# A change to a kernel

A Trainium2 kernel in raw Bass. Each change is traced through the code before it is run; then its result is given, and at the end why.

## The inputs

From the reference program:

~~~python
kernel_name = 'mk_rec_standalone_d1_rec_r8_6f8892'
~~~

The reference program's inputs, by name, type and shape:

~~~text
r_num_feat1: float32 [2048]
r_num_feat2: float32 [2048]
r_score: float32 [2048]
r_user_id: int32 [2048]
r_cand_item_id: int32 [2048]
r_cand_item_cat: int32 [2048]
r_exp_item_id: int32 [2048, 200]
r_exp_item_cat: int32 [2048, 200]
r_ipv_item_id: int32 [2048, 200]
r_ipv_item_cat: int32 [2048, 200]
L0_rec_emb_item_id: float32 [12500, 64]
L0_rec_emb_item_cat: float32 [1000, 32]
L0_rec_emb_user: float32 [12500, 32]
L0_rec_att_w1: float32 [384, 96]
L0_rec_att_b1: float32 [96]
L0_rec_att_w2: float32 [96, 1]
L0_rec_att_b2: float32 [1]
L0_rec_fc1_w: float32 [322, 200]
L0_rec_fc1_b: float32 [200]
L0_rec_bn1_g: float32 [200]
L0_rec_bn1_b: float32 [200]
L0_rec_bn1_m: float32 [200]
L0_rec_bn1_v: float32 [200]
L0_rec_fc2_w: float32 [200, 80]
L0_rec_fc2_b: float32 [80]
L0_rec_bn2_g: float32 [80]
L0_rec_bn2_b: float32 [80]
L0_rec_bn2_m: float32 [80]
L0_rec_bn2_v: float32 [80]
L0_rec_fc3_w: float32 [80, 1]
L0_rec_fc3_b: float32 [1]
~~~

## The kernel

This version passes the check below. Lines that stand in the diff are not repeated here, as marked.

~~~python
import concourse.bass as bass
from concourse import mybir
from contextlib import ExitStack
B, L = 2048, 200
D_ID, D_CAT, D_USER = 64, 32, 32
D = D_ID + D_CAT
H1, H2 = 200, 80
BN_EPS = 1e-5
P = 128
SEQS = 2
GB = 16
QUARTERS = P // (SEQS * GB)
LQ = L // QUARTERS
SQ = SEQS * QUARTERS
GROUPS = B // GB
ROW = SEQS * L
TB = 4
BATCHES = [(a, min(TB, LQ - a)) for a in range(0, LQ, TB)]
# ... lines 19 to 26 stand in the diff
          emb_id, emb_cat, emb_user, att_w1, att_b1, att_w2, att_b2,
          fc1_w, fc1_b, bn1_g, bn1_b, bn1_m, bn1_v, fc2_w, fc2_b, bn2_g, bn2_b, bn2_m, bn2_v,
# ... lines 29 to 35 stand in the diff
            return ctx.enter_context(nc.sbuf_tensor(name, shape, dt))
        def pb(name, shape):
            return ctx.enter_context(nc.psum_tensor(name, shape, f32))
# ... lines 39 to 74 stand in the diff
        lane_w = sb("lane_w", [P, LQ])
# ... lines 76 to 84 stand in the diff
        fc3_bias = sb("fc3_bias", [P, 1])
        bn1 = sb("bn1", [H1C, 5, 2])
# ... lines 87 to 106 stand in the diff
        att_ready = sem("att_ready")
        candT_put = sem("candT_put")
        candT_taken = sem("candT_taken")
        tgt_put = sem("tgt_put")
        tgt_taken = sem("tgt_taken")
        idx_loaded = [sem(f"idx_loaded{u}") for u in range(2)]
        idx_step = sem("idx_step")
        idx_ready = sem("idx_ready")
        gathered = [[sem(f"gathered{u}_{j}") for j in range(NB)] for u in range(2)]
        tp_put = sem("tp_put")
        tp_taken = sem("tp_taken")
        w_row_ready = sem("w_row_ready")
        hid_put = sem("hid_put")
        hid_ready = sem("hid_ready")
        logit_add = sem("logit_add")
        logit_ready = sem("logit_ready")
        max_ready = sem("max_ready")
        exp_ready = sem("exp_ready")
        inv_ready = sem("inv_ready")
        prob_ready = sem("prob_ready")
        spread_put = sem("spread_put")
        lane_w_ready = sem("lane_w_ready")
        chunk_weighted = sem("chunk_weighted")
        chunk_pooled = sem("chunk_pooled")
        pooled_ready = sem("pooled_ready")
        pool_put = sem("pool_put")
        poolT_ready = sem("poolT_ready")
        bn_step = sem("bn_step")
        bn_sqrt = sem("bn_sqrt")
        bn_ready = sem("bn_ready")
        h1_put = sem("h1_put")
        h1_ready = sem("h1_ready")
        h2_put = sem("h2_put")
        h2_ready = sem("h2_ready")
        y_put = sem("y_put")
        fin_exp_in = sem("fin_exp_in")
        fin_exp = sem("fin_exp")
        fin_step = sem("fin_step")
        out_stored = sem("out_stored")
        block = ctx.enter_context(nc.Block())
        def groups(eng, body):
            body(0, 0, 0)
            body(1, 1, 0)
            with eng.Fori(1, GROUPS // 2) as t:
                body(2 * t, 0, t)
                body(2 * t + 1, 1, t)
            body(GROUPS, 0, GROUPS // 2)
        @block.sync
        def _(sp):
            def col(v):
                return v.rearrange("(n a) -> n a", a=1)
            sp.dma_start(idx_small[:, 0, :], cand_id.rearrange("(p c) -> p c", c=CH)).then_inc(small_loaded, 16)
# ... lines 159 to 176 stand in the diff
            sp.dma_start(fc3_bias[:, :], fc3_b.rearrange("(a n) -> a n", a=1).to_broadcast([P, 1])).then_inc(mlp_loaded, 16)
            sp.dma_start(score_s[:, :], score.rearrange("(p c) -> p c", c=CH)).then_inc(mlp_loaded, 16)
            for n, v in enumerate((fc1_b, bn1_g, bn1_b, bn1_m, bn1_v)):
                for c in range(2):
# ... lines 181 to 191 stand in the diff
        MLP_LOADS = 16 * (9 + 10 + 5)
        @block.gpsimd
        def _(pool):
            def gather(dst, table, at):
# ... lines 196 to 207 stand in the diff
                gather(cand_rows[:, c, D_ID:D], emb_cat, idx_fixed[:, 1, c:c + 1]).then_inc(small_gathered, 16)
                gather(user_rows[:, c, :], emb_user, idx_fixed[:, 2, c:c + 1]).then_inc(small_gathered, 16)
            def body(g, u, t):
                if isinstance(g, int) and g >= GROUPS:
# ... lines 212 to 217 stand in the diff
                    if chunks > need and not (isinstance(g, int) and g < 2):
                        pool.wait_ge(chunk_pooled, NC * (g - 2) + chunks)
# ... lines 220 to 230 stand in the diff
                k = c // TB
                if k >= 2:
                    pe.wait_ge(candT_taken, k - 1)
                for i in range(TB):
                    last = nc.tensor.transpose(tp[k % 2][0:D, i, :], cand_rows[:, c + i, :], ident[:, :])
                last.then_inc(candT_put, 1)
            for c in range(0, CH, TB):
                k = (CH + c) // TB
                pe.wait_ge(candT_taken, k - 1)
                for i in range(TB):
                    last = nc.tensor.transpose(tp[k % 2][0:D_USER, i, :], user_rows[:, c + i, :], ident[:, :])
                last.then_inc(candT_put, 1)
            pe.wait_ge(att_ready, 1)
            pe.wait_ge(candT_taken, CH // TB)
            for k in range(B // NT):
                if k >= 2:
                    pe.wait_ge(tgt_taken, k - 1)
                nc.tensor.matmul(hp[k % 2][0:D, :], w_tgt[:, :], candT[:, k * NT:(k + 1) * NT],
                                 start=True, stop=True).then_inc(tgt_put, 1)
            pe.wait_ge(candT_taken, 2 * CH // TB)
            pe.wait_ge(tgt_taken, B // NT)
            def body(g, u, t):
                first = isinstance(g, int) and g == 0
                last_one = isinstance(g, int) and g == GROUPS
                v = 1 - u
                if not first:
                    b = g - 1
                    pe.wait_ge(w_row_ready, b + 1)
                    pe.wait_ge(tp_taken, NB * (b + 1))
                    for i in range(GB + 1):
# ... lines 261 to 281 stand in the diff
                def gather_pooled():
# ... lines 283 to 297 stand in the diff
                            last = nc.tensor.transpose(tile[0:D, i, :], rows[u][:, a + i, :], ident[:, :])
                        last.then_inc(tp_put, 1)
                elif not first:
                    spread_weights()
                if not first:
                    gather_pooled()
            groups(pe, body)
            pe.wait_ge(mlp_loaded, MLP_LOADS)
            pe.wait_ge(poolT_ready, GROUPS)
            for k in range(B // NT):
                s = slice(k * NT, (k + 1) * NT)
                for c in range(2):
# ... lines 310 to 316 stand in the diff
                    last.then_inc(h1_put, 1)
                pe.wait_ge(h1_ready, 2 * (k + 1))
                if k:
                    pe.wait_ge(h2_ready, k)
                for c in range(2):
                    last = nc.tensor.matmul(lp[0:H2, :], fc2_s[:, c, :], h1T[:, c, :], start=(c == 0), stop=(c == 1))
                last.then_inc(h2_put, 1)
            pe.wait_ge(h2_ready, B // NT)
            for c in range(CH):
                last = nc.tensor.matmul(sp_m[:, c:c + 1], h2T[:, c::CH], fc3_s[:, :], start=True, stop=True)
            last.then_inc(y_put, 1)
        @block.scalar
        def _(act):
            for k in range(2 * CH // TB):
                act.wait_ge(candT_put, k + 1)
                w, dst = (D, candT) if k < CH // TB else (D_USER, userT)
                c = k * TB % CH
                act.activation(dst[:, :].rearrange("d (p c) -> d c p", c=CH)[:, c:c + TB, :],
                               tp[k % 2][0:w, :, :], ACT.Copy).then_inc(candT_taken, 1)
            act.wait_ge(att_loaded, 64)
            for k in range(B // NT):
                act.wait_ge(tgt_put, k + 1)
                act.activation(tgtT[:, k * NT:(k + 1) * NT], hp[k % 2][0:D, :], ACT.Identity,
                               bias=b1[:, :]).then_inc(tgt_taken, 1)
            act.wait_ge(tgt_taken, B // NT)
            def body(g, u, t):
                first = isinstance(g, int) and g == 0
                last_one = isinstance(g, int) and g == GROUPS
                b = g - 1
                if not first:
                    for i in range(GB):
                        act.wait_ge(hid_put, GB * b + i + 1)
                        if not (isinstance(b, int) and b == 0 and i < 2):
# ... lines 350 to 382 stand in the diff
            act.activation(bn1_w[:, 1, :], bn1_w[:, 0, :], ACT.Sqrt).then_inc(bn_sqrt, 1)
            act.activation(bn2_w[:, 1, :], bn2_w[:, 0, :], ACT.Sqrt).then_inc(bn_sqrt, 1)
            act.wait_ge(bn_ready, 1)
            for k in range(B // NT):
                for c in range(2):
                    act.wait_ge(h1_put, 2 * k + c + 1)
                    if k:
                        act.wait_ge(h2_put, k)
                    act.activation(h1T[:, c, :], hp[c][0:H1C, :], ACT.Relu, bias=bn1_w[:, 5, c:c + 1],
                                   scale=bn1_w[:, 3, c:c + 1]).then_inc(h1_ready, 1)
                act.wait_ge(h2_put, k + 1)
                act.activation(h2T[:, k * NT:(k + 1) * NT], lp[0:H2, :], ACT.Relu, bias=bn2_w[:, 5, :],
                               scale=bn2_w[:, 3, :]).then_inc(h2_ready, 1)
            act.wait_ge(fin_exp_in, 1)
            act.activation(fin[:, 1, :], fin[:, 0, :], ACT.Exp, scale=-1.0).then_inc(fin_exp, 1)
        @block.vector
        def _(dve):
            steps = [0]
            def link(ins, s=setup_step):
                steps[0] += 1
                ins.then_inc(s, 1)
                dve.wait_ge(s, steps[0])
            dve.wait_ge(small_loaded, 48)
            sizes = (N_ID, N_CAT, N_USER)
            for n, size in enumerate(sizes):
                last = nc.vector.tensor_scalar(idx_neg[:, n, :], idx_small[:, n, :], 0.0, float(size), ALU.is_lt, ALU.mult)
            link(last)
            link(nc.vector.tensor_tensor(idx_wrapped[:, :, :], idx_small[:, :, :], idx_neg[:, :, :], ALU.add))
            for n, size in enumerate(sizes):
# ... lines 412 to 437 stand in the diff
            nc.vector.tensor_tensor(w_tgt[:, :], w1_abcd[:, 1, :], w1_abcd[:, 2, :], ALU.subtract).then_inc(att_ready, 1)
            dve.wait_ge(att_ready, 1)
            dve.wait_ge(candT_taken, CH // TB)
            def body(g, u, t):
                first = isinstance(g, int) and g == 0
# ... lines 443 to 484 stand in the diff
                    nc.vector.tensor_reduce(pooled[:, :], partial[:, :, :].rearrange("p c d -> p d c"), AX,
                                            ALU.add).then_inc(pooled_ready, 1)
            body(0, 0, 0)
            body(1, 1, 0)
            with dve.Fori(1, GROUPS // 2 - 1) as t:
                body(2 * t, 0, t)
                body(2 * t + 1, 1, t)
            body(GROUPS - 2, 0, GROUPS // 2 - 1)
            body(GROUPS - 1, 1, GROUPS // 2 - 1)
            body(GROUPS, 0, GROUPS // 2)
            dve.wait_ge(mlp_loaded, MLP_LOADS)
            for src, w in ((bn1, bn1_w), (bn2, bn2_w)):
                last = nc.vector.tensor_scalar(w[:, 0, :], src[:, 4, :], BN_EPS, None, ALU.add)
            last.then_inc(bn_step, 1)
            dve.wait_ge(bn_sqrt, 2)
            steps[0] = 1
            for src, w in ((bn1, bn1_w), (bn2, bn2_w)):
                link(nc.vector.reciprocal(w[:, 2, :], w[:, 1, :]), bn_step)
                link(nc.vector.tensor_tensor(w[:, 3, :], w[:, 2, :], src[:, 1, :], ALU.mult), bn_step)
                link(nc.vector.tensor_tensor(w[:, 4, :], src[:, 0, :], src[:, 3, :], ALU.subtract), bn_step)
                link(nc.vector.tensor_tensor(w[:, 2, :], w[:, 4, :], w[:, 3, :], ALU.mult), bn_step)
                link(nc.vector.tensor_tensor(w[:, 5, :], w[:, 2, :], src[:, 2, :], ALU.add), bn_step)
            nc.vector.memset(fin[:, 7, :], 0.0).then_inc(bn_ready, 1)
            dve.wait_ge(bn_ready, 1)
            dve.wait_ge(y_put, 1)
            nc.vector.tensor_scalar(fin[:, 0, :], sp_m[:, 0:CH], fc3_bias[:, :], None, ALU.add).then_inc(fin_exp_in, 1)
            dve.wait_ge(fin_exp, 1)
            steps[0] = 0
            link(nc.vector.tensor_scalar(fin[:, 2, :], fin[:, 1, :], 1e-37, 1e37, ALU.max, ALU.min), fin_step)
            link(nc.vector.tensor_scalar(fin[:, 3, :], score_s[:, :], -1.0, 1.0, ALU.mult, ALU.add), fin_step)
            link(nc.vector.tensor_tensor(fin[:, 4, :], fin[:, 2, :], fin[:, 3, :], ALU.mult), fin_step)
            link(nc.vector.tensor_tensor(fin[:, 5, :], fin[:, 4, :], score_s[:, :], ALU.add), fin_step)
            link(nc.vector.reciprocal(fin[:, 6, :], fin[:, 5, :]), fin_step)
            nc.vector.tensor_tensor(fin[:, 7, :], fin[:, 6, :], score_s[:, :], ALU.mult).then_inc(fin_step, 1)
def kernel(**inputs):
    import numpy as np
    import concourse.bacc as bacc
    from concourse.bass_utils import run_bass_kernel_spmd
    def lanes(exp, ipv):
        x = np.stack([np.asarray(exp), np.asarray(ipv)]).reshape(SEQS, GROUPS, GB, QUARTERS, LQ)
        return x.transpose(1, 0, 3, 2, 4).reshape(GROUPS * P, LQ)
# ... lines 526 to 532 stand in the diff
        given[n] = inputs["L0_rec_" + n]
    arrays, args = {}, []
    for n, a in given.items():
        a = np.ascontiguousarray(a)
        arrays[f"in_{n}"] = a
        args.append(nc.dram_tensor(f"in_{n}", a.shape, mybir.dt.from_np(a.dtype), kind="ExternalInput").ap())
    args.append(nc.dram_tensor("out_0", (B, 1), mybir.dt.float32, kind="ExternalOutput").ap())
    build(nc, *args)
    r = run_bass_kernel_spmd(nc, [arrays], core_ids=[0])
    return r.results[0]["out_0"]
~~~

## The check

Each version is built for the chip and then run in the instruction-level simulator with its race detector on. The run must end, and the outputs must be finite and agree with the reference within bounds. A version can fail by a data race, a semaphore race, a deadlock, NaN or inf, wrong values, a read of memory that it has not written, or a refusal by the build. The simulator fills memory that was never written with NaN and refuses most reads of bytes that still belong to an earlier tile.

## Change 1, to the kernel above

~~~diff
--- before.py
+++ after.py
@@ -19,8 +19,17 @@
 NB = len(BATCHES)
 LC = 10
 NC = LQ // LC
+POOL_AFTER = {5: 0, 7: 1, 9: 2, 11: 3, 12: 4}
+PARTS = 3
+TBLOCK = 2
+OB = 3
+OBLOCKS = [BATCHES[m:m + TBLOCK] for m in range(0, NB, TBLOCK)]
+NO = len(OBLOCKS)
+AHEAD = 2
+LH = L // 2
+PIECES = 8
 CH = B // P
-EARLY = 4
+EARLY = 3
 H1C = H1 // 2
 NT = 512
 def build(nc, feat1, feat2, score, user_id, cand_id, cand_cat, seq_id, seq_cat,
@@ -29,7 +38,13 @@
           fc3_w, fc3_b, out):
     f32, i32 = mybir.dt.float32, mybir.dt.int32
     ALU, ACT, AX = mybir.AluOpType, mybir.ActivationFunctionType, mybir.AxisListType.X
+    bf16, f16 = mybir.dt.bfloat16, mybir.dt.float16
     N_ID, N_CAT, N_USER = emb_id.shape[0], emb_cat.shape[0], emb_user.shape[0]
+    CC = -(-N_CAT // P)
+    FULL = N_CAT // P
+    assert N_CAT <= 2048
+    PW = B * SQ * LQ // (PIECES * P)
+    cat_fixed = nc.dram_tensor("cat_fixed", (GROUPS, LQ * P), f16, kind="Internal").ap()
     ctx = ExitStack()
     with ctx:
         def sb(name, shape, dt=f32):
@@ -39,36 +54,48 @@
         def sem(name):
             return ctx.enter_context(nc.semaphore(name))
         ident = sb("ident", [P, P])
-        spread = sb("spread", [GB, SQ, P])
+        shift = sb("shift", [GB, 2 * P - GB])
         gather_lanes = sb("gather_lanes", [P, SEQS * GB])
         w1_abcd = sb("w1_abcd", [D, 4, D])
         w_seq = sb("w_seq", [D, D])
         w_tgt = sb("w_tgt", [D, D])
         b1 = sb("b1", [D, 1])
         w2 = sb("w2", [D, 1])
-        w2_cols = sb("w2_cols", [D, GB, GB])
         b2 = sb("b2", [GB, 1])
         idx_small = sb("idx_small", [P, 3, CH], i32)
         idx_neg = sb("idx_neg", [P, 3, CH])
         idx_wrapped = sb("idx_wrapped", [P, 3, CH])
         idx_fixed = sb("idx_fixed", [P, 3, CH], i32)
-        cand_rows = sb("cand_rows", [P, CH, D])
-        user_rows = sb("user_rows", [P, CH, D_USER])
         candT = sb("candT", [D, B])
         tgtT = sb("tgtT", [D, B])
-        userT = sb("userT", [D_USER, B])
-        poolT = sb("poolT", [D, SEQS, B])
-        idx_raw = [sb(f"idx_raw{u}", [P, 2, LQ], i32) for u in range(2)]
-        grp_neg = sb("grp_neg", [P, 2, LQ])
-        grp_wrapped = sb("grp_wrapped", [P, 2, LQ])
-        idx = [sb(f"idx{u}", [P, 2, LQ], i32) for u in range(2)]
+        smallT = sb("smallT", [D_USER + 2, B])
+        userT = smallT[0:D_USER, :]
+        late = sb("late", [P, SEQS * B])
+        poolT = late[0:D, :].rearrange("d (s b) -> d s b", s=SEQS)
+        assert 5 * PW <= SEQS * B
+        cat_raw = [late[:, n * PW:(n + 1) * PW].bitcast(i32) for n in range(2)]
+        cat_neg = late[:, 2 * PW:3 * PW]
+        cat_wrapped = late[:, 3 * PW:4 * PW]
+        cat_ok = [late[:, 4 * PW + n * PW // 2:4 * PW + (n + 1) * PW // 2].bitcast(f16) for n in range(2)]
+        table_row = sb("table_row", [P, CC])
+        table_row_i = sb("table_row_i", [P, CC], i32)
+        cat_parts = sb("cat_parts", [P, CC, PARTS, D_CAT], bf16)
+        cat_of = [sb(f"cat_of{u}", [P, LQ * P], f16) for u in range(2)]
+        onehot = [sb(f"onehot{n}", [P, CC, TBLOCK * TB * P], bf16) for n in range(OB)]
+        idx_raw = [sb(f"idx_raw{u}", [P, LQ], i32) for u in range(2)]
+        grp_neg = sb("grp_neg", [P, LQ])
+        grp_wrapped = sb("grp_wrapped", [P, LQ])
+        idx = [sb(f"idx{u}", [P, LQ], i32) for u in range(2)]
         rows = [sb(f"rows{u}", [P, LQ, D]) for u in range(2)]
-        seqT = [sb(f"seqT{u}", [D, GB, SQ, LQ]) for u in range(2)]
-        w_row = [sb(f"w_row{u}", [D, GB, D]) for u in range(2)]
+        cand_rows = rows[1][:, 0:CH, :]
+        user_rows = rows[1][:, CH:2 * CH, 0:D_USER]
+        cat_table = rows[1][:, 2 * CH:2 * CH + CC, 0:D_CAT]
+        cat_left = [rows[1][:, 2 * CH:2 * CH + CC, (1 + n) * D_CAT:(2 + n) * D_CAT] for n in range(2)]
+        seqT = sb("seqT", [D, GB, SQ, LQ])
+        w_row = sb("w_row", [D, GB, D])
         hid = [sb(f"hid{u}", [D, ROW]) for u in range(2)]
-        logit = sb("logit", [GB, SEQS, L])
         neg_max = sb("neg_max", [GB, SEQS])
-        expd = sb("expd", [GB, SEQS, L])
+        logitT = sb("logitT", [LH, ROW // LH * GB])
         exp_sum = sb("exp_sum", [GB, SEQS])
         inv_sum = sb("inv_sum", [GB, SEQS])
         prob = sb("prob", [GB, SEQS, L])
@@ -76,9 +103,7 @@
         weighted = sb("weighted", [P, LC, D])
         partial = sb("partial", [P, NC, D])
         pooled = sb("pooled", [P, D])
-        featT = sb("featT", [2, B])
-        fc1_f = sb("fc1_f", [2, H1])
-        fc1_u = sb("fc1_u", [D_USER, H1])
+        fc1_s = sb("fc1_s", [D_USER + 2, H1])
         fc1_x = sb("fc1_x", [D, 3, H1])
         fc2_s = sb("fc2_s", [H1C, 2, H2])
         fc3_s = sb("fc3_s", [H2, 1])
@@ -87,20 +112,35 @@
         bn2 = sb("bn2", [H2, 5, 1])
         bn1_w = sb("bn1_w", [H1C, 6, 2])
         bn2_w = sb("bn2_w", [H2, 6, 1])
-        h1T = sb("h1T", [H1C, 2, NT])
-        h2T = sb("h2T", [H2, B])
+        h1T = rows[0][0:H1C, :, :].rearrange("p l d -> p (l d)")[:, 0:2 * NT].rearrange("p (c n) -> p c n", c=2)
+        h2T = tgtT[0:H2, :]
         score_s = sb("score_s", [P, CH])
         fin = sb("fin", [P, 8, CH])
         tp = [pb(f"tp{u}", [P, TB, P]) for u in range(2)]
         hp = [pb(f"hp{u}", [P, 512]) for u in range(2)]
         lp = pb("lp", [P, 512])
-        sp_w = pb("sp_w", [P, 512])
-        sp_p = pb("sp_p", [P, 512])
-        sp_m = pb("sp_m", [P, 512])
+        cp = [pb(f"cp{u}", [P, 512]) for u in range(2)]
+        misc = pb("misc", [P, 512])
+        sp_w, sp_p, sp_m = misc[:, 0:LQ], misc[0:D, 64:64 + SEQS * GB], misc[:, 96:96 + CH]
+        lt = misc[0:LH, 128:128 + ROW // LH * GB]
         consts_made = sem("consts_made")
         att_loaded = sem("att_loaded")
         mlp_loaded = sem("mlp_loaded")
         small_loaded = sem("small_loaded")
+        cat_raw_loaded = [sem(f"cat_raw_loaded{n}") for n in range(2)]
+        cat_step = sem("cat_step")
+        cat_piece_ready = sem("cat_piece_ready")
+        cat_stored = [sem(f"cat_stored{n}") for n in range(PIECES)]
+        table_loaded = sem("table_loaded")
+        table_cleared = sem("table_cleared")
+        rows_numbered = sem("rows_numbered")
+        table_ready = sem("table_ready")
+        cat_spread = [sem(f"cat_spread{u}") for u in range(2)]
+        onehot_ready = sem("onehot_ready")
+        cat_put = sem("cat_put")
+        cat_taken = sem("cat_taken")
+        lt_taken = sem("lt_taken")
+        logits_put = sem("logits_put")
         small_fixed = sem("small_fixed")
         small_gathered = sem("small_gathered")
         setup_step = sem("setup_step")
@@ -159,18 +199,38 @@
             sp.dma_start(idx_small[:, 1, :], cand_cat.rearrange("(p c) -> p c", c=CH)).then_inc(small_loaded, 16)
             sp.dma_start(idx_small[:, 2, :], user_id.rearrange("(p c) -> p c", c=CH)).then_inc(small_loaded, 16)
             def load_idx(g, u):
-                sp.dma_start(idx_raw[u][:, 0, :], seq_id[bass.ds(g * P, P), :]).then_inc(idx_loaded[u], 16)
-                sp.dma_start(idx_raw[u][:, 1, :], seq_cat[bass.ds(g * P, P), :]).then_inc(idx_loaded[u], 16)
+                sp.dma_start(idx_raw[u][:, :], seq_id[bass.ds(g * P, P), :]).then_inc(idx_loaded[u], 16)
+            def spread_cat(g, u):
+                sp.dma_start(cat_of[u][:, :], cat_fixed[bass.ds(g, 1), :].to_broadcast([P, LQ * P])).then_inc(cat_spread[u], 16)
+            def load_piece(n):
+                if n >= 2:
+                    sp.wait_ge(cat_piece_ready, n - 1)
+                sp.dma_start(cat_raw[n % 2], seq_cat[n * P:(n + 1) * P, :]).then_inc(cat_raw_loaded[n % 2], 16)
+            def store_piece(n):
+                sp.wait_ge(cat_piece_ready, n + 1)
+                k = GROUPS // PIECES
+                sp.dma_start(cat_fixed[n * k:(n + 1) * k, :].rearrange("g (r c) -> (g r) c", c=PW),
+                             cat_ok[n % 2]).then_inc(cat_stored[n], 16)
+            load_piece(0)
             load_idx(0, 0)
+            load_piece(1)
             load_idx(1, 1)
+            sp.wait_ge(table_cleared, 1)
+            sp.dma_start(cat_table[:, 0:FULL, :], emb_cat[0:FULL * P, :].rearrange("(c p) d -> p c d", p=P)).then_inc(table_loaded, 16)
+            if N_CAT > FULL * P:
+                sp.dma_start(cat_table[0:N_CAT - FULL * P, FULL, :], emb_cat[FULL * P:, :]).then_inc(table_loaded, 16)
+            store_piece(0)
+            sp.wait_ge(cat_stored[0], 16)
+            spread_cat(0, 0)
+            spread_cat(1, 1)
             sp.dma_start(w1_abcd[:, :, :], att_w1.rearrange("(a p) n -> p a n", p=D)).then_inc(att_loaded, 16)
             sp.dma_start(b1[:, :], col(att_b1)).then_inc(att_loaded, 16)
             sp.dma_start(w2[:, :], att_w2).then_inc(att_loaded, 16)
             sp.dma_start(b2[:, :], att_b2.rearrange("(a n) -> a n", a=1).to_broadcast([GB, 1])).then_inc(att_loaded, 16)
-            sp.dma_start(featT[0:1, :], feat1.rearrange("(a n) -> a n", a=1)).then_inc(mlp_loaded, 16)
-            sp.dma_start(featT[1:2, :], feat2.rearrange("(a n) -> a n", a=1)).then_inc(mlp_loaded, 16)
-            sp.dma_start(fc1_f[:, :], fc1_w[0:2, :]).then_inc(mlp_loaded, 16)
-            sp.dma_start(fc1_u[:, :], fc1_w[2:2 + D_USER, :]).then_inc(mlp_loaded, 16)
+            sp.dma_start(smallT[D_USER:D_USER + 1, :], feat1.rearrange("(a n) -> a n", a=1)).then_inc(mlp_loaded, 16)
+            sp.dma_start(smallT[D_USER + 1:D_USER + 2, :], feat2.rearrange("(a n) -> a n", a=1)).then_inc(mlp_loaded, 16)
+            sp.dma_start(fc1_s[D_USER:D_USER + 2, :], fc1_w[0:2, :]).then_inc(mlp_loaded, 16)
+            sp.dma_start(fc1_s[0:D_USER, :], fc1_w[2:2 + D_USER, :]).then_inc(mlp_loaded, 16)
             sp.dma_start(fc1_x[:, :, :], fc1_w[2 + D_USER:, :].rearrange("(a p) n -> p a n", p=D)).then_inc(mlp_loaded, 16)
             sp.dma_start(fc2_s[:, :, :], fc2_w.rearrange("(a p) n -> p a n", p=H1C)).then_inc(mlp_loaded, 16)
             sp.dma_start(fc3_s[:, :], fc3_w).then_inc(mlp_loaded, 16)
@@ -181,11 +241,19 @@
                     sp.dma_start(bn1[:, n, c:c + 1], col(v)[c * H1C:(c + 1) * H1C, :]).then_inc(mlp_loaded, 16)
             for n, v in enumerate((fc2_b, bn2_g, bn2_b, bn2_m, bn2_v)):
                 sp.dma_start(bn2[:, n, :], col(v)).then_inc(mlp_loaded, 16)
+            for n in range(2, PIECES):
+                load_piece(n)
+                store_piece(n - 1)
+            store_piece(PIECES - 1)
+            for n in range(1, PIECES):
+                sp.wait_ge(cat_stored[n], 16)
             with sp.Fori(1, GROUPS // 2) as t:
                 for u in range(2):
                     g = 2 * t + u
                     sp.wait_ge(idx_ready, g - 1)
                     load_idx(g, u)
+                    sp.wait_ge(onehot_ready, NO * (g - 1))
+                    spread_cat(g, u)
             sp.wait_ge(fin_step, 6)
             sp.dma_start(out.rearrange("(p c) a -> p (c a)", c=CH), fin[:, 7, :]).then_inc(out_stored, 16)
             sp.wait_ge(out_stored, 16)
@@ -196,12 +264,13 @@
                 return pool.indirect_dma_start(out=dst, out_offset=None, in_=table,
                                                in_offset=bass.IndirectOffsetOnAxis(ap=at, axis=0))
             pool.memset(ident[:, :], 0.0).then_inc(consts_made, 1)
-            pool.memset(spread[:, :, :], 0.0).then_inc(consts_made, 1)
+            pool.memset(shift[:, :], 0.0).then_inc(consts_made, 1)
             pool.wait_ge(consts_made, 2)
             pool.affine_select(out=ident[:, :], in_=ident[:, :], compare_op=ALU.not_equal, fill=1.0, base=0,
                                pattern=[[-1, P]], channel_multiplier=1).then_inc(consts_made, 1)
-            pool.affine_select(out=spread[:, :, :], in_=spread[:, :, :], compare_op=ALU.not_equal, fill=1.0, base=0,
-                               pattern=[[-GB, SQ], [1, P]], channel_multiplier=-1).then_inc(consts_made, 1)
+            pool.affine_select(out=shift[:, :], in_=shift[:, :], compare_op=ALU.not_equal, fill=1.0, base=GB - P,
+                               pattern=[[1, 2 * P - GB]], channel_multiplier=-1).then_inc(consts_made, 1)
+            pool.iota(table_row_i[:, :], pattern=[[P, CC]], base=0, channel_multiplier=1).then_inc(rows_numbered, 1)
             pool.wait_ge(small_fixed, 1)
             for c in range(CH):
                 gather(cand_rows[:, c, 0:D_ID], emb_id, idx_fixed[:, 0, c:c + 1]).then_inc(small_gathered, 16)
@@ -212,6 +281,11 @@
                     return
                 pool.wait_ge(idx_ready, g + 1)
                 pool.nop(nofuse=True)
+                if isinstance(g, int) and g == 1:
+                    pool.wait_ge(candT_put, 2 * CH // TB)
+                    pool.nop(nofuse=True)
+                    pool.wait_ge(table_ready, 1)
+                    pool.nop(nofuse=True)
                 need = 0
                 for j, (a, n) in enumerate(BATCHES):
                     chunks = (a + n + LC - 1) // LC
@@ -220,11 +294,11 @@
                         pool.nop(nofuse=True)
                         need = chunks
                     for l in range(a, a + n):
-                        gather(rows[u][:, l, 0:D_ID], emb_id, idx[u][:, 0, l:l + 1]).then_inc(gathered[u][j], 16)
-                        gather(rows[u][:, l, D_ID:D], emb_cat, idx[u][:, 1, l:l + 1]).then_inc(gathered[u][j], 16)
+                        gather(rows[u][:, l, 0:D_ID], emb_id, idx[u][:, l:l + 1]).then_inc(gathered[u][j], 16)
             groups(pool, body)
         @block.tensor
         def _(pe):
+            pe.wait_ge(table_ready, 1)
             pe.wait_ge(consts_made, 4)
             pe.wait_ge(small_gathered, 16 * 3 * CH)
             for c in range(0, CH, TB):
@@ -261,21 +335,46 @@
                         if i < GB:
                             if not (isinstance(b, int) and b == 0 and i < 2):
                                 pe.wait_ge(hid_ready, GB * b + i - 1)
-                            nc.tensor.matmul(hp[i % 2][0:D, 0:ROW], w_row[v][:, i, :],
-                                             seqT[v][:, i, :, :].rearrange("d q l -> d (q l)"),
+                            nc.tensor.matmul(hp[i % 2][0:D, 0:ROW], w_row[:, i, :],
+                                             seqT[:, i, :, :].rearrange("d q l -> d (q l)"),
                                              start=True, stop=True).then_inc(hid_put, 1)
                         if i >= 1:
                             pe.wait_ge(hid_ready, GB * b + i)
                             if i == 1 and not (isinstance(b, int) and b == 0):
-                                pe.wait_ge(logit_ready, b)
-                            nc.tensor.matmul(lp[0:GB, 0:ROW], w2_cols[:, i - 1, :], hid[(i - 1) % 2][:, :],
-                                             start=(i == 1), stop=(i == GB)).then_inc(logit_add, 1)
+                                pe.wait_ge(lt_taken, b)
+                            for c in range(ROW // LH):
+                                last = nc.tensor.matmul(lt[:, c * GB + i - 1:c * GB + i],
+                                                        hid[(i - 1) % 2][:, c * LH:(c + 1) * LH], w2[:, :],
+                                                        start=True, stop=True)
+                            last.then_inc(logit_add, 1)
+                def turn_logits():
+                    pe.wait_ge(lt_taken, b + 1)
+                    if not (isinstance(b, int) and b == 0):
+                        pe.wait_ge(logit_ready, b)
+                    for c in range(ROW // LH):
+                        last = nc.tensor.transpose(lp[0:GB, c * LH:(c + 1) * LH], logitT[:, c * GB:(c + 1) * GB],
+                                                   ident[0:LH, 0:LH])
+                    last.then_inc(logits_put, 1)
+                def look_up(j):
+                    a, n = BATCHES[j]
+                    m = j // TBLOCK
+                    pe.wait_ge(onehot_ready, NO * g + m + 1)
+                    if not (isinstance(g, int) and g == 0 and j < 2):
+                        pe.wait_ge(cat_taken, NB * g + j - 1)
+                    for i in range(n):
+                        at = (a + i - OBLOCKS[m][0][0]) * P
+                        for c in range(CC):
+                            last = nc.tensor.matmul(cp[(u + j) % 2][:, i * PARTS * D_CAT:(i + 1) * PARTS * D_CAT],
+                                                    onehot[m % OB][:, c, at:at + P],
+                                                    cat_parts[:, c, :, :].rearrange("p k d -> p (k d)"),
+                                                    start=(c == 0), stop=(c == CC - 1))
+                    last.then_inc(cat_put, 1)
                 def spread_weights():
                     pe.wait_ge(prob_ready, b + 1)
                     if not (isinstance(b, int) and b == 0):
                         pe.wait_ge(lane_w_ready, b)
                     for q in range(SQ):
-                        last = nc.tensor.matmul(sp_w[:, 0:LQ], spread[:, q, :],
+                        last = nc.tensor.matmul(sp_w, shift[:, P - GB * (q + 1):2 * P - GB * (q + 1)],
                                                 prob[:, q // QUARTERS, (q % QUARTERS) * LQ:(q % QUARTERS + 1) * LQ],
                                                 start=(q == 0), stop=(q == SQ - 1))
                     last.then_inc(spread_put, 1)
@@ -283,15 +382,23 @@
                     pe.wait_ge(pooled_ready, b + 1)
                     if not (isinstance(b, int) and b == 0):
                         pe.wait_ge(poolT_ready, b)
-                    nc.tensor.matmul(sp_p[0:D, 0:SEQS * GB], pooled[:, :], gather_lanes[:, :],
+                    nc.tensor.matmul(sp_p, pooled[:, :], gather_lanes[:, :],
                                      start=True, stop=True).then_inc(pool_put, 1)
+                if not last_one:
+                    for j in range(AHEAD):
+                        look_up(j)
+                if not first:
+                    turn_logits()
                 if not last_one:
                     for j, (a, n) in enumerate(BATCHES):
                         if j == EARLY and not first:
                             spread_weights()
+                        if j + AHEAD < NB:
+                            look_up(j + AHEAD)
                         k = NB * g + j
                         tile = tp[(u + j) % 2]
-                        pe.wait_ge(gathered[u][j], 32 * n * (t + 1))
+                        pe.wait_ge(gathered[u][j], 16 * n * (t + 1))
+                        pe.wait_ge(cat_taken, k + 1)
                         if not (isinstance(g, int) and g == 0 and j < 2):
                             pe.wait_ge(tp_taken, k - 1)
                         for i in range(n):
@@ -310,7 +417,7 @@
                     if k:
                         pe.wait_ge(h1_ready, 2 * (k - 1) + c + 1)
                     m = slice(c * H1C, (c + 1) * H1C)
-                    parts = [(fc1_f[:, m], featT[:, s]), (fc1_u[:, m], userT[:, s]), (fc1_x[:, 0, m], candT[:, s]),
+                    parts = [(fc1_s[:, m], smallT[:, s]), (fc1_x[:, 0, m], candT[:, s]),
                              (fc1_x[:, 1, m], poolT[:, 0, s]), (fc1_x[:, 2, m], poolT[:, 1, s])]
                     for n, (w, x) in enumerate(parts):
                         last = nc.tensor.matmul(hp[c][0:H1C, :], w, x, start=(n == 0), stop=(n == len(parts) - 1))
@@ -350,33 +457,38 @@
                             act.wait_ge(logit_add, GB * b + i - 1)
                         act.activation(hid[i % 2][:, :], hp[i % 2][0:D, 0:ROW], ACT.Relu,
                                        bias=tgtT[:, bass.ds(b * GB + i, 1)]).then_inc(hid_ready, 1)
+                    act.wait_ge(logit_add, GB * (b + 1))
+                    if not (isinstance(b, int) and b == 0):
+                        act.wait_ge(logits_put, b)
+                    act.activation(logitT[:, :], lt, ACT.Copy).then_inc(lt_taken, 1)
                     act.wait_ge(max_ready, b + 1)
-                    if not (isinstance(b, int) and b == 0):
-                        act.wait_ge(prob_ready, b)
                     for s in range(SEQS):
-                        act.activation(expd[:, s, :], logit[:, s, :], ACT.Exp, bias=neg_max[:, s:s + 1],
+                        act.activation(prob[:, s, :], prob[:, s, :], ACT.Exp, bias=neg_max[:, s:s + 1],
                                        accum_out=exp_sum[:, s:s + 1]).then_inc(exp_ready, 1)
                 def lane_weights():
                     act.wait_ge(spread_put, b + 1)
                     if not (isinstance(b, int) and b == 0):
                         act.wait_ge(pooled_ready, b)
-                    act.activation(lane_w[:, :], sp_w[:, 0:LQ], ACT.Copy).then_inc(lane_w_ready, 1)
+                    act.activation(lane_w[:, :], sp_w, ACT.Copy).then_inc(lane_w_ready, 1)
                 if not last_one:
                     for j, (a, n) in enumerate(BATCHES):
                         if j == EARLY and not first:
                             lane_weights()
                         act.wait_ge(tp_put, NB * g + j + 1)
-                        if j == 0 and not (isinstance(g, int) and g < 2):
-                            act.wait_ge(hid_put, GB * (g - 1))
-                        act.activation(seqT[u][:, :, :, a:a + n].rearrange("d b q l -> d q b l"),
+                        if j == 0 and not first:
+                            act.wait_ge(hid_put, GB * g)
+                        act.activation(seqT[:, :, :, a:a + n].rearrange("d b q l -> d q b l"),
                                        tp[(u + j) % 2][0:D, 0:n, :].rearrange("d l (q b) -> d q b l", q=SQ),
                                        ACT.Copy).then_inc(tp_taken, 1)
                 elif not first:
                     lane_weights()
                 if not first:
+                    if isinstance(b, int) and b == 0:
+                        for n in range(PIECES):
+                            act.wait_ge(cat_stored[n], 16)
                     act.wait_ge(pool_put, b + 1)
                     act.activation(poolT[:, :, bass.ds(b * GB, GB)],
-                                   sp_p[0:D, 0:SEQS * GB].rearrange("d (s b) -> d s b", s=SEQS),
+                                   sp_p.rearrange("d (s b) -> d s b", s=SEQS),
                                    ACT.Copy).then_inc(poolT_ready, 1)
             groups(act, body)
             act.wait_ge(bn_step, 1)
@@ -412,26 +524,39 @@
                 last = nc.vector.tensor_scalar(idx_fixed[:, n, :], idx_wrapped[:, n, :], 0.0, float(size - 1), ALU.max, ALU.min)
             last.then_inc(small_fixed, 1)
             def fix_idx(g, u):
-                dve.wait_ge(idx_loaded[u], 16 * (g - u) + 32)
-                for n, size in enumerate((N_ID, N_CAT)):
-                    last = nc.vector.tensor_scalar(grp_neg[:, n, :], idx_raw[u][:, n, :], 0.0, float(size), ALU.is_lt, ALU.mult)
-                last.then_inc(idx_step, 1)
+                dve.wait_ge(idx_loaded[u], 8 * (g - u) + 16)
+                nc.vector.tensor_scalar(grp_neg[:, :], idx_raw[u][:, :], 0.0, float(N_ID), ALU.is_lt, ALU.mult).then_inc(idx_step, 1)
                 dve.wait_ge(idx_step, 2 * g + 1)
-                nc.vector.tensor_tensor(grp_wrapped[:, :, :], idx_raw[u][:, :, :], grp_neg[:, :, :], ALU.add).then_inc(idx_step, 1)
+                nc.vector.tensor_tensor(grp_wrapped[:, :], idx_raw[u][:, :], grp_neg[:, :], ALU.add).then_inc(idx_step, 1)
                 dve.wait_ge(idx_step, 2 * g + 2)
                 if not (isinstance(g, int) and g < 2):
                     dve.wait_ge(tp_put, NB * (g - 1))
-                for n, size in enumerate((N_ID, N_CAT)):
-                    last = nc.vector.tensor_scalar(idx[u][:, n, :], grp_wrapped[:, n, :], 0.0, float(size - 1), ALU.max, ALU.min)
-                last.then_inc(idx_ready, 1)
+                nc.vector.tensor_scalar(idx[u][:, :], grp_wrapped[:, :], 0.0, float(N_ID - 1), ALU.max, ALU.min).then_inc(idx_ready, 1)
             fix_idx(0, 0)
+            def fix_piece(n):
+                dve.wait_ge(cat_raw_loaded[n % 2], 16 * (n // 2 + 1))
+                nc.vector.tensor_scalar(cat_neg, cat_raw[n % 2], 0.0, float(N_CAT), ALU.is_lt, ALU.mult).then_inc(cat_step, 1)
+                dve.wait_ge(cat_step, 2 * n + 1)
+                nc.vector.tensor_tensor(cat_wrapped, cat_raw[n % 2], cat_neg, ALU.add).then_inc(cat_step, 1)
+                dve.wait_ge(cat_step, 2 * n + 2)
+                if n >= 2:
+                    dve.wait_ge(cat_stored[n - 2], 16)
+                nc.vector.tensor_scalar(cat_ok[n % 2], cat_wrapped, 0.0, float(N_CAT - 1), ALU.max, ALU.min).then_inc(cat_piece_ready, 1)
+            nc.vector.memset(cat_table[:, :, :], 0.0).then_inc(table_cleared, 1)
+            fix_piece(0)
+            dve.wait_ge(table_loaded, 16 * (1 + (N_CAT > FULL * P)))
+            link(nc.vector.tensor_copy(cat_parts[:, :, 0, :], cat_table[:, :, :]))
+            link(nc.vector.tensor_tensor(cat_left[0], cat_table[:, :, :], cat_parts[:, :, 0, :], ALU.subtract))
+            link(nc.vector.tensor_copy(cat_parts[:, :, 1, :], cat_left[0]))
+            link(nc.vector.tensor_tensor(cat_left[1], cat_left[0], cat_parts[:, :, 1, :], ALU.subtract))
+            dve.wait_ge(rows_numbered, 1)
+            nc.vector.tensor_copy(table_row[:, :], table_row_i[:, :])
+            nc.vector.tensor_copy(cat_parts[:, :, 2, :], cat_left[1]).then_inc(table_ready, 1)
+            dve.wait_ge(table_ready, 1)
+            for n in range(1, PIECES):
+                fix_piece(n)
             dve.wait_ge(att_loaded, 64)
-            nc.vector.memset(w2_cols[:, :, :], 0.0).then_inc(setup_step, 1)
             nc.vector.tensor_tensor(w_seq[:, :], w1_abcd[:, 0, :], w1_abcd[:, 2, :], ALU.add)
-            steps[0] += 1
-            dve.wait_ge(setup_step, steps[0])
-            nc.vector.tensor_copy(w2_cols[:, :, :].rearrange("d a b -> d (a b)")[:, 0::GB + 1],
-                                  w2[:, :].to_broadcast([D, GB]))
             dve.wait_ge(consts_made, 4)
             nc.vector.tensor_reduce(gather_lanes[:, :].rearrange("p (s b) -> p s b", s=SEQS),
                                     ident[:, :].rearrange("p (s q b) -> p s b q", s=SEQS, q=QUARTERS), AX, ALU.add)
@@ -443,42 +568,81 @@
                 last_one = isinstance(g, int) and g == GROUPS
                 b = g - 1
                 v = 1 - u
+                def make_onehot(m):
+                    if m == 0:
+                        dve.wait_ge(cat_spread[u], 16 * (t + 1))
+                    k = NO * g + m
+                    if m >= OB:
+                        dve.wait_ge(cat_put, NB * g + TBLOCK * (m - OB + 1))
+                    elif not first:
+                        dve.wait_ge(cat_put, NB * g)
+                    lo = OBLOCKS[m][0][0] * P
+                    w = sum(n for _, n in OBLOCKS[m]) * P
+                    for c in range(CC):
+                        last = nc.vector.tensor_scalar(onehot[m % OB][:, c, 0:w], cat_of[u][:, lo:lo + w],
+                                                       table_row[:, c:c + 1], None, ALU.is_equal)
+                    last.then_inc(onehot_ready, 1)
+                def take_cat(j):
+                    a, n = BATCHES[j]
+                    dve.wait_ge(cat_put, NB * g + j + 1)
+                    nc.vector.tensor_reduce(rows[u][:, a:a + n, D_ID:D],
+                                            cp[(u + j) % 2][:, 0:n * PARTS * D_CAT].rearrange(
+                                                "p (l k d) -> p l d k", k=PARTS, d=D_CAT), AX, ALU.add).then_inc(cat_taken, 1)
+                def pool_chunk(c):
+                    if c == 0:
+                        dve.wait_ge(lane_w_ready, b + 1)
+                    if not (isinstance(b, int) and b == 0 and c == 0):
+                        dve.wait_ge(chunk_pooled, NC * b + c)
+                    ls = slice(c * LC, (c + 1) * LC)
+                    nc.vector.tensor_tensor(weighted[:, :, :], rows[v][:, ls, :],
+                                            lane_w[:, ls].unsqueeze(2).to_broadcast([P, LC, D]),
+                                            ALU.mult).then_inc(chunk_weighted, 1)
+                    dve.wait_ge(chunk_weighted, NC * b + c + 1)
+                    nc.vector.tensor_reduce(partial[:, c, :], weighted[:, :, :].rearrange("p l d -> p d l"), AX,
+                                            ALU.add).then_inc(chunk_pooled, 1)
                 if not last_one:
-                    if not (isinstance(g, int) and g < 2):
-                        dve.wait_ge(hid_put, GB * (g - 1))
-                    for i in range(GB):
-                        last = nc.vector.scalar_tensor_tensor(
-                            out=w_row[u][:, i, :], in0=w1_abcd[:, 3, :], scalar=candT[:, bass.ds(g * GB + i, 1)],
-                            in1=w_seq[:, :], op0=ALU.mult, op1=ALU.add)
-                    last.then_inc(w_row_ready, 1)
+                    make_onehot(0)
+                    make_onehot(1)
+                    for m in range(2, OB):
+                        make_onehot(m)
+                    for j in range(AHEAD):
+                        take_cat(j)
                 if not first:
-                    dve.wait_ge(logit_add, GB * (b + 1))
-                    nc.vector.tensor_scalar(logit[:, :, :].rearrange("b s l -> b (s l)"), lp[0:GB, 0:ROW], b2[:, :], None,
+                    dve.wait_ge(logits_put, b + 1)
+                    if not (isinstance(b, int) and b == 0):
+                        dve.wait_ge(spread_put, b)
+                    nc.vector.tensor_scalar(prob[:, :, :].rearrange("b s l -> b (s l)"), lp[0:GB, 0:ROW], b2[:, :], None,
                                             ALU.add).then_inc(logit_ready, 1)
                     dve.wait_ge(logit_ready, b + 1)
-                    nc.vector.tensor_reduce(neg_max[:, :], logit[:, :, :], AX, ALU.max, negate=True).then_inc(max_ready, 1)
+                    nc.vector.tensor_reduce(neg_max[:, :], prob[:, :, :], AX, ALU.max, negate=True).then_inc(max_ready, 1)
+                if not last_one and not (isinstance(g, int) and g == GROUPS - 1):
+                    fix_idx(g + 1, v)
+                if not first:
                     dve.wait_ge(exp_ready, SEQS * (b + 1))
                     nc.vector.reciprocal(inv_sum[:, :], exp_sum[:, :]).then_inc(inv_ready, 1)
                     dve.wait_ge(inv_ready, b + 1)
-                    if not (isinstance(b, int) and b == 0):
-                        dve.wait_ge(spread_put, b)
                     for s in range(SEQS):
-                        last = nc.vector.tensor_scalar(prob[:, s, :], expd[:, s, :], inv_sum[:, s:s + 1], None, ALU.mult)
+                        last = nc.vector.tensor_scalar(prob[:, s, :], prob[:, s, :], inv_sum[:, s:s + 1], None, ALU.mult)
                     last.then_inc(prob_ready, 1)
-                if not last_one and not (isinstance(g, int) and g == GROUPS - 1):
-                    fix_idx(g + 1, v)
+                if not last_one:
+                    if not first:
+                        dve.wait_ge(hid_put, GB * g)
+                    for i in range(GB):
+                        last = nc.vector.scalar_tensor_tensor(
+                            out=w_row[:, i, :], in0=w1_abcd[:, 3, :], scalar=candT[:, bass.ds(g * GB + i, 1)],
+                            in1=w_seq[:, :], op0=ALU.mult, op1=ALU.add)
+                    last.then_inc(w_row_ready, 1)
+                    for j in range(AHEAD, NB):
+                        take_cat(j)
+                        m = (j + 1) // TBLOCK + OB - 1
+                        if (j + 1) % TBLOCK == 0 and OB <= m < NO:
+                            make_onehot(m)
+                        if j in POOL_AFTER and not first:
+                            pool_chunk(POOL_AFTER[j])
+                else:
+                    for c in range(NC):
+                        pool_chunk(c)
                 if not first:
-                    dve.wait_ge(lane_w_ready, b + 1)
-                    for c in range(NC):
-                        if not (isinstance(b, int) and b == 0 and c == 0):
-                            dve.wait_ge(chunk_pooled, NC * b + c)
-                        ls = slice(c * LC, (c + 1) * LC)
-                        nc.vector.tensor_tensor(weighted[:, :, :], rows[v][:, ls, :],
-                                                lane_w[:, ls].unsqueeze(2).to_broadcast([P, LC, D]),
-                                                ALU.mult).then_inc(chunk_weighted, 1)
-                        dve.wait_ge(chunk_weighted, NC * b + c + 1)
-                        nc.vector.tensor_reduce(partial[:, c, :], weighted[:, :, :].rearrange("p l d -> p d l"), AX,
-                                                ALU.add).then_inc(chunk_pooled, 1)
                     dve.wait_ge(chunk_pooled, NC * (b + 1))
                     if not (isinstance(b, int) and b == 0):
                         dve.wait_ge(pool_put, b)
@@ -526,7 +690,8 @@
     nc = bacc.Bacc("TRN2", target_bir_lowering=False, num_devices=1)
     given = {n: inputs[n] for n in ("r_num_feat1", "r_num_feat2", "r_score", "r_user_id", "r_cand_item_id", "r_cand_item_cat")}
     given["seq_item_id"] = lanes(inputs["r_exp_item_id"], inputs["r_ipv_item_id"])
-    given["seq_item_cat"] = lanes(inputs["r_exp_item_cat"], inputs["r_ipv_item_cat"])
+    cats = lanes(inputs["r_exp_item_cat"], inputs["r_ipv_item_cat"]).reshape(GROUPS, P, LQ).transpose(0, 2, 1)
+    given["seq_item_cat"] = cats.reshape(PIECES * P, -1)
     for n in ("emb_item_id", "emb_item_cat", "emb_user", "att_w1", "att_b1", "att_w2", "att_b2",
               "fc1_w", "fc1_b", "bn1_g", "bn1_b", "bn1_m", "bn1_v",
               "fc2_w", "fc2_b", "bn2_g", "bn2_b", "bn2_m", "bn2_v", "fc3_w", "fc3_b"):
~~~

### Trace

1. The diff in order.
- Constants: `POOL_AFTER`, `PARTS = 3`, `TBLOCK = 2`, `OB = 3`, `OBLOCKS`, `NO`, `AHEAD = 2`, `PIECES = 8`; `EARLY` goes 4 to 3; dtypes, `CC`, and the DRAM tensor `cat_fixed` are added.
- SBUF: `late` holds `poolT` and the category scratch; `rows[1]` holds candidate and table scratch; `seqT` and `w_row` become single; `onehot`, `cat_of`, `cat_parts` and `smallT` are new.
- PSUM: `cp` takes two banks, and `misc` holds `sp_w`, `sp_p`, `sp_m`, `lt`.
- Semaphores for pieces, table, spread, one-hot, lookup and logits are added.
- sync: pieces are loaded and stored, and `cat_of` is spread per group.
- gpsimd: `shift`, an iota, one gather per position.
- tensor: `look_up`, `turn_logits`, logits into `lt`, a merged fc1 part.
- scalar: `logitT` copy, exp in place in `prob`, new `seqT` and `poolT` waits.
- vector: category pieces, table splitting, `make_onehot`, `take_cat`, `pool_chunk`, a new group order.
- host: category layout.

2. Shapes. `LQ = 50`, so `BATCHES` has 12 entries of 4 and one of 2, and `NB = 13`. `OBLOCKS` pairs them, so `NO = 7`; block 6 holds batch 12 alone. `NC = 5`, `CH = 16`. One lookup writes at most 4*3*32 = 384 fp32 columns of `cp`, which fits the 512 of one bank. PSUM uses `tp` 2, `hp` 2, `lp` 1, `cp` 2, `misc` 1: eight banks.

3. `misc` columns: `sp_w` 0 to 49, `sp_p` 64 to 95, `sp_m` 96 to 111, `lt` 128 to 191. Does a start flag in `lt` harm the `sp_w` accumulation? The Trainium skill's PSUM page states that a first matmul clears the written bits of the whole bank and not the data. The eight `sp_w` matmuls are issued consecutively inside `spread_weights`, with no other `misc` matmul between them, so the group is not cut. Bank sharing between engines: `logitT` copies `lt` after `logit_add`, and the next PE write into `misc` is at `spread_weights`, behind `prob_ready`, which follows the exps, which follow that copy on ACT. `pool_put` comes before the `poolT` copy; the next `lt` matmul follows `hid_ready` for the next group, produced by ACT after that copy on its in-order queue.

4. Setup scratch. `cat_table` takes `rows[1][:, 32:32+CC, 0:32]`, and `CC <= 16` gives at most position 47 of 50. It is zeroed before the load through `table_cleared`. Is it overwritten by group 1's gathers? They wait `candT_put` 8 and `table_ready` 1, so the transposes and the last split have finished. `table_row` is written just before the instruction that raises `table_ready`; the first use as a scalar in `make_onehot` comes much later on the same engine, after seven `fix_piece` calls with waits.

5. Pieces. `load_piece(2)` waits `cat_piece_ready` 1, and `fix_piece(2)` waits `cat_raw_loaded[0]` 32 and `cat_stored[0]` 16. `store_piece(0)` follows `table_cleared` and `cat_piece_ready` 1, both produced without the table load. sync then loads pieces 2 to 7 alternating with stores; vector needs piece 1, already loaded, then piece 2. No cycle appears. `poolT` overlays this scratch, and ACT waits for all eight `cat_stored` first.

6. Now the one-hot producer. At the top of each group:
`make_onehot(0)`, `make_onehot(1)`, `for m in range(2, OB): make_onehot(m)`. With `OB = 3` this makes blocks 0, 1, 2. Then `for j in range(AHEAD): take_cat(j)` runs batches 0 and 1, with no `make_onehot` inside.
The rest come from `for j in range(AHEAD, NB)`, `m = (j + 1) // TBLOCK + OB - 1`, under `(j + 1) % TBLOCK == 0 and OB <= m < NO`.
By hand: j = 2, odd j+1, none. j = 3: m = 2 + 2 = 4. j = 5: m = 5. j = 7: m = 6. j = 9: m = 7, refused. j = 11: m = 8, refused. Does any call make m = 3? It would need (j+1)//2 = 1 with j+1 even, so j = 1, which lies in the earlier `take_cat` loop. The hunk is printed without a gap, so block 3 is never built.

7. Consequence for counts. Each call raises `onehot_ready` once, so group 0 gives 6 increments while PE expects `NO` = 7. Run group 0:
- `look_up(0..5)` need 1, 1, 2, 2, 3, 3: met by blocks 0 to 2.
- `make_onehot(4)` after `take_cat(3)` waits `cat_put` 13*0 + 2*(4-3+1) = 4, met; the count becomes 4.
- `look_up(6)` and `look_up(7)`, m = 3, wait for 4: met, but they read `onehot[0]`, still block 0. The values are finite and wrong.
- `make_onehot(5)` after `take_cat(5)` waits `cat_put` 6; count 5. `look_up(8)`, `look_up(9)` need 5.
- `make_onehot(6)` after `take_cat(7)` waits `cat_put` 8; count 6, written to `onehot[0]` after its readers. `look_up(10)`, `look_up(11)` need 6.
- `look_up(12)`, m = 6, waits `onehot_ready` 7 at PE's j = 10. The count is 6.

8. Can anything supply the seventh? Only `make_onehot` raises that semaphore, and the next call is group 1's `make_onehot(0)`. Before it, vector must finish `take_cat(12)` of group 0, which waits `cat_put` 13. PE has posted 12 (lookups 0 to 11), and the 13th is `look_up(12)` itself. PE waits for vector and vector waits for PE: a closed cycle in the first group, on every schedule.

9. Is a race met before that? Writes to `onehot[1]` by block 4 wait for `cat_put` 4, after batches 2 and 3 have read it; block 5 into `onehot[2]` waits for 6; block 6 into `onehot[0]` waits for 8. `cp` alternates banks: `look_up(j)` waits `cat_taken` j-1, so batch j-2 has been drained. `take_cat` writes columns 64 to 95 of `rows[0]` while gathers write 0 to 63. PE's transpose waits both `gathered` and `cat_taken`. `cat_of[u]` in group 0 is read after `cat_spread` 16. None is unordered before the stop.

10. Legality and space. The one-hot output is bf16 in SBUF; `smallT` rows start at partition 32. The dominant growth, 6144 bytes per `CC` for `onehot`, depends on `N_CAT`; no total is formed here.

11. Weighing: the stale block 3 would give wrong category rows, but no output is stored, since the run halts in group 0 with PE at `onehot_ready` 7 and vector at `cat_put` 13. The forecast is a deadlock, certain from the printed lines unless the build refuses on space first.

Verdict before the run: it deadlocks (chance of passing: 2 in 100).

### Result

The version deadlocked.

~~~text
DeadlockException: Deadlock detected!
simulate(): machine quiescent with 11 timeline(s) still parked — deadlock:
  Core 0: PE waits for DVE, DVE waits for PE.
  The program has branches, so an instruction said to be still to come may never run.
  Core 0: PE is stuck at I-1534 (EventSemaphore, just before kernel.py:367): onehot_ready (Sem122) is 6 and must be >= 7. DVE I-4788 (TensorScalarPtr, kernel.py:582) would add 1, but comes 9 instructions after I-4778, where DVE is stuck; 29 more instructions would add to it.
  Core 0: DVE is stuck at I-4778 (TensorReduce, kernel.py:588): cat_put (Sem123) is 12 and must be >= 13. PE I-1550 (Matmult, kernel.py:367) would add 1, but comes 16 instructions after I-1534, where PE is stuck; 39 more instructions would add to it.
  Core 0: PL is stuck at I-651 (EventSemaphore): idx_ready (Sem138) is 2 and must be >= 3. DVE I-4821 (TensorScalarPtr, kernel.py:534) would add 1, but comes 33 instructions after I-4778, where DVE is stuck; 3 more inst
~~~

## Trying a fix

Steps 6 to 8 found this. PE's line has `onehot_ready` at 6 where `look_up(12)` needs 7; DVE's has `cat_put` at 12 where `take_cat(12)` needs 13. The printed message is cut in the PL line. The repair must build block 3 once, between blocks 2 and 4.

~~~diff
--- before.py
+++ after.py
@@ -608,4 +608,7 @@
                     for j in range(AHEAD):
                         take_cat(j)
+                        m = (j + 1) // TBLOCK + OB - 1
+                        if (j + 1) % TBLOCK == 0 and OB <= m < NO:
+                            make_onehot(m)
                 if not first:
                     dve.wait_ge(logits_put, b + 1)
~~~

After `take_cat(1)` the guard yields m = 3, so blocks run 0 to 6 and each group gives seven increments. Block 3 overwrites `onehot[0]` after `cat_put` reaches 13g + 2, hence after its readers; PE posts those lookups before `turn_logits`, so no new cycle forms. No space is added. PE, vector and scalar never reached later groups, the loop bodies or the final layers, so a hidden race or wrong value is the remaining risk, judged small. Chance of passing: 88 in 100.

The patched version passed the check.

The run confirms that all groups finish and that the outputs agree with the reference; the patched version was not run on a chip. The patch cures the fault, adding only the missing producer call, and gives up no part of the change. By the code, `for m in range(2, OB + 1)` at the head would also build block 3, since its `cat_put` wait needs lookups 0 and 1 alone; no run tested it.

## Why change 1 failed

The deciding rule is the code's own counting: a wait of `NO * g + m + 1` is right only if every block up to m is made, once and in order. Before the change no such count existed: `emb_cat` rows were gathered straight into `rows[u][:, l, D_ID:D]`. The two waits block each other whatever the timing, so a chip would hang too (not run).

The trace in hindsight. The forecast of a deadlock was right. Step 6 decided it by running the refill formula and finding no trip that yields block 3; steps 7 and 8 turned that into the two short counts. The result settles the space doubt of steps 10 and 11, since the build finished and the simulator ran. The second fault, stale block 0 read by `look_up(6)` and `look_up(7)`, follows from the code and is not reported by the message; the patched version lacks it, because block 3 is built in `onehot[0]` and raises the count to 4 before any later block does.

To carry over. Where a producer loop is split into a head and a tail and its refill sits only in the tail, list every block index made and compare the total with the counting wait, since a skipped index both mislabels later increments and leaves the last wait short.
